# A change to a kernel

A Trainium2 kernel in raw Bass. Each change is traced through the code before it is run; then its result is given, and at the end why.

## The inputs

From the reference program:

~~~python
kernel_name = 'mk_seq_postln_d1_jaxref_r8_f0c93c'
~~~

The reference program's inputs, by name, type and shape:

~~~text
L0_attn_x: float32 [8, 512, 256]
L0_attn_Wq: float32 [16, 256, 16]
L0_attn_bq: float32 [16, 16]
L0_attn_Wk: float32 [16, 256, 16]
L0_attn_bk: float32 [16, 16]
L0_attn_Wv: float32 [16, 256, 16]
L0_attn_bv: float32 [16, 16]
L0_attn_Wo: float32 [256, 256]
L0_attn_bo: float32 [256]
L0_ffn_gate_w: float32 [256, 768]
L0_ffn_up_w: float32 [256, 768]
L0_ffn_down_w: float32 [768, 256]
L0_ffn_gate_scale: float32 [768]
L0_ffn_up_scale: float32 [768]
L0_ffn_down_scale: float32 [256]
~~~

## The kernel

This version passes the check below. Parts that the changes do not touch are left out, as marked.

~~~python
import concourse.bass as bass
from concourse import mybir
from concourse.alu_op_type import AluOpType as ALU
from contextlib import ExitStack
F32 = mybir.dt.float32
F32R = mybir.dt.float32r
BF16 = mybir.dt.bfloat16
FP8 = mybir.dt.float8e4
ACT = mybir.ActivationFunctionType
AX = mybir.AxisListType
def layer(nc, x, xT_in, wq, bq, wk, bk, wv, bv, wo, bo, gate_w, up_w, down_w, gate_s, up_s, down_s, out):
    B, T, C = x.shape
    D = 16
    H = C // D
    HG = 4
    G = H // HG
    P = 128
    TB = T // P
    KC = C // P
    I = gate_w.shape[1]
    IC = I // P
    SCALE = float(D) ** -0.5
    EPS = 1e-5
    NP = 6
    RM, RP = 2, 2 + NP * D
    MG = 5
    RA = RP + -(-P // MG)
    R0 = RP // 32 * 32
    HW = 32
    NCONST = 3
    NLATE = 4
    CONSTS = 8 + 2 * MG
    QC = KC * I // 4
    NQ = 3 * KC * I // QC
    QW = 8 * NQ // 3
    W = B * G
    NU = 10
    NM = 6
    q_scratch = nc.dram_tensor("q_scratch", (H * D, NP, T), BF16, kind="Internal").ap()
    k_scratch = nc.dram_tensor("k_scratch", (H * D, NP, T), BF16, kind="Internal").ap()
    m_scratch = nc.dram_tensor("m_scratch", (G, RM * HG, T), BF16, kind="Internal").ap()
    ctx = ExitStack()
    with ctx:
        def sb(name, shape, dt=F32):
            return ctx.enter_context(nc.sbuf_tensor(name, shape, dt))
        def sem(name):
            return ctx.enter_context(nc.semaphore(name))
        ident = sb("ident", [P, P])
        ident_bf = sb("ident_bf", [P, P], BF16)
# ... lines 50 to 52 left out
        b_v, b_o, s_down = sb("b_v", [P, C]), sb("b_o", [P, C]), sb("s_down", [P, C])
# ... lines 54 to 62 left out
        mask_q, mask_k = sb("mask_q", [P, P], BF16), sb("mask_k", [P, P], BF16)
# ... lines 64 to 75 left out
        def carve(cols, dt=F32):
            return place[0].enter_context(nc.sbuf_tensor(next(names), [P, cols], dt))[:, :]
# ... lines 78 to 80 left out
        q_st = carve(H * T, BF16).rearrange("p (g h t) -> p g h t", g=G, h=HG)
        k_st = carve(H * T, BF16).rearrange("p (g h t) -> p g h t", g=G, h=HG)
        v_st = carve(2 * TB * H * HW).rearrange("p (z b h w) -> p z b h w", z=2, b=TB, h=H)
        nmax = carve(TB * HG).rearrange("p (b h) -> p b h", b=TB)
        mpart = carve(TB * 2 * HG, BF16).rearrange("p (b a h) -> p b a h", b=TB, a=2)
        mrow = carve(T, BF16)
        probs = carve(NU * T).rearrange("p (u t) -> p u t", u=NU)
        yT = carve(T)
        rsum = carve(TB * HG).rearrange("p (b h) -> p b h", b=TB)
# ... lines 90 to 99 left out
        ps = ctx.enter_context(nc.psum_tensor("ps", [P, 8, T], F32))
        MX, TM, YB, MB = 2, 5, 6, 7
        max_bf = ps[:, TM, :].bitcast(BF16)
        GATE, UP, DOWN = (2, 3, 0), (4, 5, 1), 6
        LAST = (6, 7, 2, 4)
        resid_v = resid[:, :].rearrange("p (n b c) -> p n b c", n=B, b=TB)
        means_v = means[:, :].rearrange("p (n b) -> p n b", n=B)
        rstd_v = rstd[:, :].rearrange("p (n b) -> p n b", n=B)
        q_in, k_in, bias_in = sem("q_in"), sem("k_in"), sem("bias_in")
        const_in, late_in = sem("const_in"), sem("late_in")
        warm_ready, act_warmed, zeros_loaded = sem("warm_ready"), sem("act_warmed"), sem("zeros_loaded")
        pool_const = sem("pool_const")
        mask_filled, mask_filled_late = sem("mask_filled"), sem("mask_filled_late")
# ... lines 113 to 122 left out
        max_full, max_taken = sem("max_full"), sem("max_taken")
        mhi_ready, mpart_ready = sem("mhi_ready"), sem("mpart_ready")
        mT_full, mT_out = sem("mT_full"), sem("mT_out")
        mrow_stored = [sem(f"mrow_stored{g}") for g in range(G)]
        mrow_loaded = [sem(f"mrow_loaded{g}") for g in range(G)]
        st_full, exp_done = sem("st_full"), sem("exp_done")
        masked = sem("masked")
# ... lines 130 to 146 left out
        def wait(eng, s, value):
            if value > 0:
                eng.wait_ge(s, value)
        ONES = 1.0019378662109375
        def fill_mask(eng, stack, rows, g):
            return eng.tensor_copy(stack[R0:RA, g:g + 2].rearrange("p g h (b t) -> p (g h b) t", b=TB),
                                   rows[R0:RA, :].unsqueeze(1).to_broadcast([RA - R0, 2 * HG * TB, P]))
        block = ctx.enter_context(nc.Block())
        MAXIMA = ((3, (0, 1)), (2, (0, 1)), (3, (2, 3)), (2, (2, 3)), (1, (0, 1, 2, 3)), (0, (0, 1, 2, 3)))
        def max_cols(u, h):
            i, heads = MAXIMA[u]
            at = (h - heads[0]) * (T if i > 1 else P * (i + 1))
            return MX + 2 * (u % 2) + at // T, at % T
        def prob_cols(j, h):
            return ((h, 0), (HG + h, 0), (2 * HG + h // 2, 2 * P * (h % 2)), (HG + h, 3 * P))[j]
        def groups_done(n, t):
            return NU * (G * n + 2 * t + 2)
        def attention_over(eng):
            for s, count in [(st_full, NU * W), (max_full, NM * W), (pv_done, 2 * W), (mT_full, W),
                             (late_in, 16 * NLATE)]:
                eng.wait_ge(s, count)
            for k in range(4):
                eng.wait_ge(part_stored[k], 48 * B)
                eng.wait_ge(lo_ready[k], B)
                eng.wait_ge(mrow_stored[k], 16 * B)
        @block.sync
        def _(sp):
            def store_parts(n, k):
                dst = (q_scratch if k % 2 == 0 else k_scratch)[P * (k // 2):P * (k // 2) + P]
                for g in (2 * (k // 2), 2 * (k // 2) + 1):
                    wait(sp, stack_loaded[g], n * 48 - 16)
                sp.wait_ge(mid_ready[k], n + 1)
                if k % 2 == 0:
                    sp.dma_start(dst[:, 0:3, :], part[:, k, 0:1, :].to_broadcast([P, 3, T])).then_inc(part_stored[k], 16)
                    sp.dma_start(dst[:, 3:5, :], part[:, k, 1:2, :].to_broadcast([P, 2, T])).then_inc(part_stored[k], 16)
                    sp.wait_ge(lo_ready[k], n + 1)
                    sp.dma_start(dst[:, 5:6, :], part[:, k, 2:3, :]).then_inc(part_stored[k], 16)
                else:
                    sp.dma_start(dst[:, 3:5, :], part[:, k, 0:2, :]).then_inc(part_stored[k], 16)
                    sp.dma_start(dst[:, 5:6, :], part[:, k, 0:1, :]).then_inc(part_stored[k], 16)
                    sp.wait_ge(lo_ready[k], n + 1)
                    sp.dma_start(dst[:, 0:3, :], part[:, k, :, :]).then_inc(part_stored[k], 16)
            def load_stack(n, g):
                t = g // 2
                if n:
                    sp.wait_ge(st_full, NU * (G * (n - 1) + g + 1))
                sp.wait_ge(part_stored[2 * t], (n + 1) * 48)
                sp.wait_ge(part_stored[2 * t + 1], (n + 1) * 48)
                rows = slice(64 * g, 64 * g + 64)
                sp.dma_start(q_st[RM:RP, g], q_scratch[rows].rearrange("(h d) a t -> (d a) h t", d=D)).then_inc(stack_loaded[g], 16)
                sp.dma_start(k_st[RM:RP, g], k_scratch[rows].rearrange("(h d) a t -> (d a) h t", d=D)).then_inc(stack_loaded[g], 16)
                if n:
                    sp.dma_start(q_st[0:RM, g], zero_rows[:, :].unsqueeze(1).to_broadcast([RM, HG, T])).then_inc(stack_loaded[g], 16)
            def store_mrow(n, g):
                sp.wait_ge(mT_out, n * G + g + 1)
                sp.dma_start(m_scratch[g], mrow[0:RM * HG, :]).then_inc(mrow_stored[g], 16)
            def load_mrow(n, g):
                sp.wait_ge(mrow_stored[g], (n + 1) * 16)
                sp.dma_start(q_st[0:RM, g], m_scratch[g].rearrange("(a h) t -> a h t", h=HG)).then_inc(mrow_loaded[g], 16)
            def load_xT(n):
                wait(sp, v_full, 2 * (n - 1))
                wait(sp, qk_full, 4 * (n - 1))
                sp.dma_start(xT[:, n % 2], xT_in[n]).then_inc(xT_loaded[n % 2], 16)
            def load_x(n):
                sp.dma_start(resid_v[:, n], x[n].rearrange("(b p) c -> p b c", p=P)).then_inc(x_loaded[n % 2], 16)
            def load_raw(m):
                w, q = ((gate_w, KC), (up_w, KC), (down_w, IC))[m]
                sp.dma_start(w_raw[m][:].rearrange("p (k n) -> p k n", k=q),
                             w.rearrange("(k p) n -> p k n", p=P)).then_inc(w_loaded[m], 16)
            load_xT(0)
            for dst, src in ((b_q, bq), (b_k, bk)):
                sp.dma_start(dst[:], src).then_inc(bias_in, 16)
            sp.wait_ge(dve_const, 1)
            sp.dma_start(q_st[0:RM].rearrange("p g h t -> p (g h) t"),
                         zero_rows[:, :].unsqueeze(1).to_broadcast([RM, G * HG, T])).then_inc(zeros_loaded, 16)
            sp.dma_start(w_v[:], wv.rearrange("(k p) n -> p k n", p=P)).then_inc(const_in, 16)
            for dst, src in ((b_v, bv), (b_o, bo)):
                sp.dma_start(dst[:], src.partition_broadcast(P)).then_inc(const_in, 16)
            load_xT(1)
            store_parts(0, 0)
            sp.wait_ge(lo_ready[1], 1)
            sp.dma_start(k_scratch[0:P, 0:3, :], part[:, 1, :, :]).then_inc(part_stored[1], 16)
            sp.wait_ge(mask_filled, 2)
            load_stack(0, 0)
            load_stack(0, 1)
            store_parts(0, 2)
            store_parts(0, 3)
            sp.wait_ge(mask_filled_late, 3)
            load_stack(0, 2)
            load_raw(0)
            load_x(0)
            for n in range(B):
                nxt = n + 1 < B
                load_stack(n, 3)
                store_mrow(n, 1)
                load_mrow(n, 1)
                if n == 0:
                    load_raw(1)
                    sp.dma_start(w_o[:], wo.rearrange("(k p) n -> p k n", p=P)).then_inc(late_in, 16)
                    sp.dma_start(s_down[:], down_s.partition_broadcast(P)).then_inc(late_in, 16)
                    for dst, src in ((s_gate, gate_s), (s_up, up_s)):
                        sp.dma_start(dst[:], src).then_inc(late_in, 16)
                if nxt:
                    load_x(n + 1)
                    store_parts(n + 1, 0)
                    store_parts(n + 1, 1)
                store_mrow(n, 2)
                load_mrow(n, 2)
                if n == 0:
                    load_raw(2)
                if nxt:
                    load_stack(n + 1, 0)
                    load_stack(n + 1, 1)
                store_mrow(n, 3)
                load_mrow(n, 3)
                if nxt:
                    store_parts(n + 1, 2)
# ... lines 264 to 279 left out
        def _(pool):
# ... lines 281 to 286 left out
            def refill(tile, fill, compare, base, pattern, channel):
                pool.wait_ge(pool_const, done[0])
                pool.affine_select(out=tile, in_=tile, compare_op=compare, fill=fill, base=base,
                                   pattern=pattern, channel_multiplier=channel).then_inc(pool_const, 1)
                done[0] += 1
# ... lines 292 to 297 left out
            refill(ident[:], 1.0, ALU.not_equal, 0, [[-1, P]], 1)
            assert done[0] == CONSTS
            pool.memset(k_st[0:RM, 2:G].rearrange("p g h t -> p (g h t)").bitcast(F32), ONES).then_inc(mask_filled_late, 1)
            pool.wait_ge(pool_const, CONSTS)
            for stack, rows in ((q_st, mask_q), (k_st, mask_k)):
                fill_mask(pool, stack, rows, 2).then_inc(mask_filled_late, 1)
            def add_bias(n):
                pool.wait_ge(x_loaded[n % 2], (n // 2 + 1) * 16)
                if n == 0:
                    pool.wait_ge(const_in, 16 * NCONST)
                r = resid_v[:, n]
                pool.tensor_tensor(r, r, b_o[:].unsqueeze(1).to_broadcast([P, TB, C]), ALU.add).then_inc(xb_ready, 1)
            def lo_part(n, k):
                pool.wait_ge(mid_ready[k], n + 1)
                pool.tensor_tensor(part[:, k, 2, :], rest[:, k % 2, :], part[:, k, 1, :], ALU.subtract).then_inc(lo_ready[k], 1)
            def mask_units(w, first, last, blocks, pattern):
                pool.wait_ge(exp_done, NU * w + last + 1)
                pool.affine_select(out=blocks, in_=blocks, compare_op=ALU.is_ge, fill=0.0, base=0,
                                   pattern=[*pattern, [1, P]], channel_multiplier=-1).then_inc(masked, 1)
            def take_rstd(n):
                pool.wait_ge(veps_ready, n + 1)
                pool.tensor_tensor(rstd_v[:, n], veps[:], half[:], ALU.pow).then_inc(rstd_ready, 1)
            add_bias(0)
            for n in range(B):
                for g in range(G):
                    w, split = G * n + g, n + 1 < B and g in (0, 2)
                    mask_units(w, 0, 3, probs[:, 0:HG, 0:P], [[0, HG]])
                    if split:
                        lo_part(n + 1, g)
                    if g == 1 and n + 1 < B:
                        add_bias(n + 1)
                    mask_units(w, 4, 7, probs[:, HG:2 * HG, 0:P], [[0, HG]])
                    mask_units(w, 4, 7, probs[:, HG:2 * HG, 3 * P:T], [[0, HG]])
                    mask_units(w, 8, 9, probs[:, 2 * HG:NU, :].rearrange("p u (v t) -> p (u v) t", v=2)[:, :, 0:P], [[0, HG]])
# ... lines 332 to 336 left out
            def f_lo(n, par, ic):
                pool.wait_ge(fhi_ready, n * IC + ic + 1)
                pool.tensor_tensor(f_l[:, par, ic, :], f_full[:, ic % 3, :], f_h[:, par, ic, :].bitcast(F32),
                                   ALU.subtract).then_inc(flo_ready, 1)
            def take_rstd2(n):
                pool.wait_ge(veps2_ready, n + 1)
                pool.tensor_tensor(rstd2[:], veps2[:], half[:], ALU.pow).then_inc(rstd2_ready, 1)
# ... lines 344 to 355 left out
        def _(act):
            def hi_part(n, k, bank=MB):
                bias = (b_q if k % 2 == 0 else b_k)[:, k // 2:k // 2 + 1]
                wait(act, part_stored[k], n * 48)
                act.wait_ge(qk_full, n * 4 + k + 1)
                act.activation(part[:, k, 0, :], ps[:, bank, :], ACT.Identity, bias=bias).then_inc(hi_ready, 1)
            def mid_part(n, k, src=None):
                act.wait_ge(rest_ready, n * 4 + k + 1)
                act.activation(part[:, k, 1, :], rest[:, k % 2, :] if src is None else src, ACT.Copy).then_inc(mid_ready[k], 1)
            def empty_mT(w):
                act.wait_ge(mT_full, w + 1)
                if w:
                    act.wait_ge(mrow_stored[(w - 1) % G], ((w - 1) // G + 1) * 16)
                act.activation(mrow[0:RM * HG, :], max_bf[0:RM * HG, 0:T], ACT.Copy).then_inc(mT_out, 1)
            def empty_ynT(n, c, bank=TM):
                act.wait_ge(ynT_full, n * 2 + c + 1)
                wait(act, o_full, n * 2)
                act.activation(ynT[:, c, :], ps[:, bank, :], ACT.Copy).then_inc(ynT_out, 1)
            def exps(w, u):
                act.wait_ge(st_full, NU * w + u + 1)
                if u == 0:
                    wait(act, pv_done, 2 * (w - 1) + 1)
                if u == HG:
                    wait(act, pv_done, 2 * (w - 1) + 2)
                act.activation(probs[:, u, :], ps[:, u % 2, :], ACT.Exp, scale=SCALE).then_inc(exp_done, 1)
            def empty_y(w):
                act.wait_ge(pv_done, 2 * w + 2)
                wait(act, yt_full, w)
                act.activation(yT, ps[:, YB, :], ACT.Copy).then_inc(yT_out, 1)
            def h_hi(n, par, c, bank):
                act.wait_ge(t_full, n * 2 + c + 1)
                wait(act, gu_full, (n - 1) * IC)
                act.activation(hT_h[:, par, c, :], ps[:, bank, :], ACT.Copy).then_inc(hhi_ready, 1)
# ... lines 389 to 398 left out
            act.wait_ge(mid_ready[1], 1)
            act.dma_start(dst[:, 3:5, :], part[:, 1, 0:2, :]).then_inc(part_stored[1], 16)
            act.dma_start(dst[:, 5:6, :], part[:, 1, 0:1, :]).then_inc(part_stored[1], 16)
            for m in (2, 3):
                hi_part(0, m, MX + m)
            for m in (2, 3):
                mid_part(0, m, probs[:, m, :])
            empty_mT(0)
            act.wait_ge(mT_out, 1)
            act.dma_start(m_scratch[0], mrow[0:RM * HG, :]).then_inc(mrow_stored[0], 16)
            act.wait_ge(mrow_stored[0], 16)
            act.dma_start(q_st[0:RM, 0], m_scratch[0].rearrange("(a h) t -> a h t", h=HG)).then_inc(mrow_loaded[0], 16)
            for n in range(B):
                for g in range(G):
                    w, split, last_n = G * n + g, n + 1 < B and g in (0, 2), n == B - 1
# ... lines 414 to 449 left out
            def silu(n, ic):
                act.wait_ge(gu_full, n * IC + ic + 1)
                wait(act, f_ready, n * IC + ic - 2)
                act.activation(sgate[:, ic % 3, :], ps[:, GATE[ic % 3], :], ACT.Silu, scale=s_gate[:, ic:ic + 1]).then_inc(sg_ready, 1)
            def f_hi(n, par, ic):
                act.wait_ge(f_ready, n * IC + ic + 1)
                wait(act, down_full, (n - 1) * 2)
                act.activation(f_h[:, par, ic, :], f_full[:, ic % 3, :], ACT.Copy).then_inc(fhi_ready, 1)
# ... lines 458 to 469 left out
        def _(dve):
            dve.memset(zero_rows[:], 0.0).then_inc(dve_const, 1)
            dve.memset(warm[:], 0.0).then_inc(warm_ready, 1)
            dve.memset(k_st[0:RM, 0:2].rearrange("p g h t -> p (g h t)").bitcast(F32), ONES).then_inc(dve_const, 1)
            dve.wait_ge(pool_const, 5 + MG)
            fill_mask(dve, q_st, mask_q, 0).then_inc(mask_filled, 1)
            dve.wait_ge(pool_const, 6 + 2 * MG)
            fill_mask(dve, k_st, mask_k, 0).then_inc(mask_filled, 1)
            def first_rest(k):
                dve.wait_ge(hi_ready, k + 1)
                dve.scalar_tensor_tensor(probs[:, k, :], ps[:, MX + k, :], (b_q, b_k)[k % 2][:, k // 2:k // 2 + 1],
                                         part[:, k, 0, :], ALU.add, ALU.subtract).then_inc(rest_ready, 1)
            def first_lo(k):
                dve.wait_ge(mid_ready[k], 1)
                dve.tensor_tensor(part[:, k, 2, :], probs[:, k, :], part[:, k, 1, :], ALU.subtract).then_inc(lo_ready[k], 1)
            def rest_part(n, k):
                if n > 1 or k > 1:
                    dve.wait_ge(lo_ready[(k + 2) % 4], n if k < 2 else n + 1)
                dve.wait_ge(hi_ready, n * 4 + k + 1)
                dve.scalar_tensor_tensor(rest[:, k % 2, :], ps[:, MB, :], (b_q, b_k)[k % 2][:, k // 2:k // 2 + 1],
                                         part[:, k, 0, :], ALU.add, ALU.subtract).then_inc(rest_ready, 1)
            def quantize(q):
                m, op = q // QW, q % QW
                c0, step = QC * (op // 8), op % 8
                w = w_raw[m][:, c0:c0 + QC]
                to = (w_gate, w_up, w_down)[m][:, :, :].rearrange("p k n -> p (k n)")[:, c0:c0 + QC]
                if op == 0:
                    dve.wait_ge(w_loaded[m], 16)
                wait(dve, quant, q)
                if step == 0:
                    d = dve.tensor_scalar(qa[:], w, 240.0, -240.0, ALU.min, ALU.max, saturate=False)
                elif step == 1:
                    d = dve.tensor_scalar(q_t[:], w, 0.5, 240.0, ALU.mult, ALU.min)
                elif step == 2:
                    d = dve.tensor_scalar(qb[:], q_t[:], -240.0, None, ALU.max, saturate=False)
                elif step == 3:
                    d = dve.scalar_tensor_tensor(q_d[:], qb[:], 2.0, qa[:], ALU.mult, ALU.subtract)
                elif step == 4:
                    d = dve.tensor_scalar(q_t[:], qb[:], 1.5e36, 0.0, ALU.mult, ALU.mult)
                elif step == 5:
                    d = dve.tensor_scalar(q_d[:], q_d[:], 1.5 * 2 ** 27, -1.5 * 2 ** 27, ALU.add, ALU.add)
                elif step == 6:
                    d = dve.tensor_tensor(q_t[:], q_t[:], qa[:], ALU.add)
                else:
                    d = dve.tensor_tensor(to, q_t[:], q_d[:], ALU.add)
                d.then_inc(quant, 1)
            def take_max(w, u):
                i, heads = MAXIMA[u]
                bank = MX + 2 * (u % 2)
                dve.wait_ge(max_full, NM * w + u + 1)
                if u == 0:
                    wait(dve, mpart_ready, w)
                if i > 1:
                    src = ps[:, bank:bank + 2, 0:P * (i + 1)]
                elif i == 1:
                    src = ps[:, bank:bank + 2, :].rearrange("p b (h t) -> p (b h) t", h=2)
                else:
                    src = ps[:, bank, :].rearrange("p (h t) -> p h t", h=HG)
                dve.tensor_reduce(nmax[:, i, heads[0]:heads[-1] + 1], src, AX.X, ALU.max, negate=True).then_inc(max_taken, 1)
            def split_max(w):
                dve.wait_ge(max_taken, NM * w + NM)
                wait(dve, mT_full, w)
                dve.tensor_copy(mpart[:, :, 0, :], nmax).then_inc(mhi_ready, 1)
                dve.wait_ge(mhi_ready, w + 1)
                dve.tensor_tensor(mpart[:, :, 1, :], nmax, mpart[:, :, 0, :], ALU.subtract).then_inc(mpart_ready, 1)
            def normalize_y(w):
                n, g = w // G, w % G
                y = ps[:, YB, :].rearrange("p (b h w) -> p b h w", b=TB, h=HG)
                dve.wait_ge(yt_full, w + 1)
                wait(dve, yn_ready, w)
                dve.reciprocal(rsum, y[:, :, :, D]).then_inc(sum_ready, 1)
                dve.wait_ge(sum_ready, w + 1)
                wait(dve, ynT_full, n * 2)
                dve.tensor_tensor(yn[:, :, HG * D * g:HG * D * (g + 1)].rearrange("p b (h d) -> p b h d", h=HG),
                                  y[:, :, :, 0:D], rsum.unsqueeze(3).to_broadcast([P, TB, HG, D]), ALU.mult).then_inc(yn_ready, 1)
            def empty_v(n, v, bank=MB):
                dve.wait_ge(v_full, n * 2 + v + 1)
                wait(dve, pv_done, 2 * G * (n - 1))
                dve.tensor_tensor(v_st[:, n % 2, 2 * v:2 * v + 2, :, 0:D],
                                  ps[:, bank, :].rearrange("p (b h d) -> p b h d", b=2, h=H),
                                  b_v[:].rearrange("p (h d) -> p h d", d=D).unsqueeze(1).to_broadcast([P, 2, H, D]),
                                  ALU.add).then_inc(v_out, 1)
            def empty_o(n, v):
                dve.wait_ge(o_full, n * 2 + v + 1)
                dve.wait_ge(xb_ready, n + 1)
                r = resid_v[:, n, 2 * v:2 * v + 2, :]
                dve.tensor_tensor(r, ps[:, MB, :].rearrange("p (b c) -> p b c", b=2), r, ALU.add).then_inc(o_out, 1)
            def take_stats(n, tb):
                dve.wait_ge(o_out, n * 2 + 2)
                if tb == 0:
                    wait(dve, mom_copied, n)
                dve.bn_stats(stats[:, tb, :], resid_v[:, n, tb, :]).then_inc(st1_ready, 1)
            def take_moments(n):
                dve.wait_ge(st1_ready, (n + 1) * TB)
                for tb in range(TB):
                    dve.bn_aggr(moments[:, tb, :], stats[:, tb, :]).then_inc(mom_ready, 1)
                wait(dve, rstd_ready, n)
                dve.wait_ge(mom_ready, (n + 1) * TB)
                dve.tensor_scalar(veps[:], moments[:, :, 1], EPS, None, ALU.add).then_inc(veps_ready, 1)
                dve.tensor_copy(means_v[:, n], moments[:, :, 0]).then_inc(mom_copied, 1)
            def norm_in(n):
                dve.wait_ge(rstd_ready, n + 1)
                dve.wait_ge(mom_copied, n + 1)
                for tb in range(TB):
                    r = resid_v[:, n, tb, :]
                    dve.tensor_scalar(r, r, means_v[:, n, tb:tb + 1], rstd_v[:, n, tb:tb + 1],
                                      ALU.subtract, ALU.mult).then_inc(h_ready, 1)
            def h_lo(n, par, c, bank):
                dve.wait_ge(hhi_ready, n * 2 + c + 1)
                dve.tensor_tensor(hT_l[:, par, c, :], ps[:, bank, :], hT_h[:, par, c, :].bitcast(F32), ALU.subtract).then_inc(hlo_ready, 1)
            for k in (0, 2):
                first_rest(k)
                first_rest(k + 1)
                first_lo(k)
                first_lo(k + 1)
            for z in range(2):
                dve.memset(v_st[:, z, :, :, D:HW], 0.0).then_inc(dve_const, 1)
                dve.wait_ge(dve_const, 2 * z + 3)
                dve.memset(v_st[:, z, :, :, D:D + 1], 1.0).then_inc(dve_const, 1)
            dve.wait_ge(const_in, 16 * NCONST)
            empty_v(0, 0, YB)
            empty_v(0, 1, MB)
            for w in range(2):
                for u in range(NM):
                    take_max(w, u)
                split_max(w)
            for n in range(B):
                for g in range(G):
                    w = G * n + g
                    more, split, last_n = w + 2 < W, n + 1 < B and g in (0, 2), n == B - 1
                    if more:
                        take_max(w + 2, 0)
                    quantize(3 * w)
                    if split:
                        rest_part(n + 1, g)
                    if g == 1 and n:
# ... lines 606 to 621 left out
                        h_lo(g - 2, g - 2, 1, MB)
                    if w:
                        normalize_y(w - 1)
                    quantize(3 * w + 1)
                    if more:
                        take_max(w + 2, 3)
                    if g == 3 and n:
# ... lines 629 to 632 left out
                        empty_o(n - 1, 1)
                    if g == 3 and n + 1 < B:
                        empty_v(n + 1, 1)
                    quantize(3 * w + 2)
                    if more:
                        take_max(w + 2, 4)
                        take_max(w + 2, 5)
                        split_max(w + 2)
                    if last_n and g == 1:
                        norm_in(0)
                        norm_in(1)
            normalize_y(W - 1)
            attention_over(dve)
            def fuse(n, ic):
                dve.wait_ge(sg_ready, n * IC + ic + 1)
                wait(dve, flo_ready, n * IC + ic - 2)
                dve.scalar_tensor_tensor(f_full[:, ic % 3, :], ps[:, UP[ic % 3], :], s_up[:, ic:ic + 1],
                                         sgate[:, ic % 3, :], ALU.mult, ALU.mult).then_inc(f_ready, 1)
# ... lines 651 to 663 left out
            def out_stats(n, v):
                wait(dve, mom2_ready, n * TB)
                dve.wait_ge(ysum_ready, n * 2 + v + 1)
                for tb in (2 * v, 2 * v + 1):
                    dve.bn_stats(stats[:, tb, :], y_sum[:, tb, :]).then_inc(st2_ready, 1)
            def out_moments(n):
                dve.wait_ge(st2_ready, (n + 1) * TB)
                for tb in range(TB):
                    dve.bn_aggr(moments2[:, tb, :], stats[:, tb, :]).then_inc(mom2_ready, 1)
                dve.wait_ge(mom2_ready, (n + 1) * TB)
                dve.tensor_scalar(veps2[:], moments2[:, :, 1], EPS, None, ALU.add).then_inc(veps2_ready, 1)
            def norm_out(n):
                dve.wait_ge(rstd2_ready, n + 1)
                wait(dve, stored, n * 16)
                for tb in range(TB):
                    dve.tensor_scalar(y_out[:, tb, :], y_sum[:, tb, :], moments2[:, tb, 0:1], rstd2[:, tb:tb + 1],
                                      ALU.subtract, ALU.mult).then_inc(y_ready, 1)
# ... lines 681 to 720 left out
        def _(pe):
            OUT = {"qk": (rest_ready, 4), "v": (v_out, 2), "ynT": (ynT_out, 2), "o": (o_out, 2), "hT": (hlo_ready, 2)}
            last = [None]
            def take_bank(n, kind, idx):
                if last[0] is not None:
                    ln, lkind, lidx = last[0]
                    s_out, per = OUT[lkind]
                    pe.wait_ge(s_out, ln * per + lidx + 1)
                last[0] = (n, kind, idx)
            def halves(half):
                return range(2) if half is None else (half,)
            def project_qk(n, k, half=None, bank=MB):
                if not half:
                    if bank == MB:
                        take_bank(n, "qk", k)
                    pe.wait_ge(xT_loaded[n % 2], (n // 2 + 1) * 16)
                wt, t = (w_q, w_k)[k % 2], k // 2
                for c in halves(half):
                    m = pe.matmul(ps[:, bank, :], wt[:, c, P * t:P * t + P], xT[:, n % 2, c, :], start=c == 0, stop=c == KC - 1)
                if half != 0:
                    m.then_inc(qk_full, 1)
            def project(half, v, xs, weights, full_sem, bank=MB):
# ... lines 743 to 747 left out
                if half != 0:
                    m.then_inc(full_sem, 1)
            def project_v(n, v, half=None, bank=MB):
                if not half and bank == MB:
                    take_bank(n, "v", v)
                project(half, v, xT[:, n % 2], w_v, v_full, bank)
            def transpose_max(w):
                pe.wait_ge(mpart_ready, w + 1)
                if w >= G and w % G in (1, 2):
                    pe.wait_ge(ynT_out, 2 * (w // G - 1) + w % G)
                for i in range(TB):
                    m = pe.transpose(max_bf[0:RM * HG, P * i:P * i + P], mpart[:, i].rearrange("p a h -> p (a h)"), ident_bf[:])
                m.then_inc(mT_full, 1)
            def transpose_y(w):
                pe.wait_ge(yT_out, w + 1)
                for tb in range(TB):
                    m = pe.transpose(ps[:, YB, P * tb:P * tb + P], yT[:, P * tb:P * tb + P], ident[:])
                m.then_inc(yt_full, 1)
# ... lines 766 to 774 left out
            def project_o(n, v, half=None):
                if not half:
                    take_bank(n, "o", v)
                    if n == 0:
                        pe.wait_ge(late_in, 16 * NLATE)
                    pe.wait_ge(ynT_out, (n + 1) * 2)
                project(half, v, ynT, w_o, o_full)
            def scores_max(w, u):
                i, heads = MAXIMA[u]
                g, q = w % G, slice(P * i, P * i + P)
                if u == 0:
                    if w == 2:
                        pe.wait_ge(mask_filled_late, 3)
                    pe.wait_ge(stack_loaded[g], (w // G + 1) * 48 - 16)
                wait(pe, max_taken, NM * w + u - 1)
                if u == 1:
                    wait(pe, mT_out, w)
                for h in heads:
                    bank, c0 = max_cols(u, h)
                    if i:
                        pe.matmul(ps[:, bank, c0:c0 + P * i], q_st[0:RP, g, h, q], k_st[0:RP, g, h, 0:P * i], start=True, stop=True)
                    m = pe.matmul(ps[:, bank, c0 + P * i:c0 + P * i + P], q_st[0:RA, g, h, q], k_st[0:RA, g, h, q], start=True, stop=True)
                m.then_inc(max_full, 1)
            def scores(w, u):
                g = w % G
                if u == 0:
                    pe.wait_ge(mrow_loaded[g], (w // G + 1) * 16)
                wait(pe, exp_done, NU * w + u - 1)
                if u < HG:
                    parts = ((u, 0, 0),)
                elif u < 2 * HG:
                    parts = ((u - HG, 1, 0), (u - HG, 3, 3 * P))
                else:
                    parts = ((2 * (u - 2 * HG), 2, 0), (2 * (u - 2 * HG) + 1, 2, 2 * P))
                for h, j, c0 in parts:
                    m = pe.matmul(ps[:, u % 2, c0:c0 + T - P * j], k_st[0:RP, g, h, P * j:P * j + P], q_st[0:RP, g, h, P * j:T],
                                  start=True, stop=True)
                m.then_inc(st_full, 1)
            def attend(w, j):
                g = w % G
                for h in range(HG):
                    u, c0 = prob_cols(j, h)
                    m = pe.matmul(ps[HW * h:HW * h + HW, YB, P * j:T], v_st[:, (w // G) % 2, j, HG * g + h, :],
                                  probs[:, u, c0:c0 + T - P * j], start=j == 0, stop=j == TB - 1)
                return m
            def attend_first(w):
                pe.wait_ge(masked, 4 * w + 1)
                wait(pe, yn_ready, w)
                pe.wait_ge(v_out, 2 * (w // G) + 2)
                attend(w, 0).then_inc(pv_done, 1)
            def attend_rest(w):
                pe.wait_ge(masked, 4 * w + 4)
                attend(w, 1)
                attend(w, 2)
                attend(w, 3).then_inc(pv_done, 1)
            def transpose_h(n, c, bank):
                for tb in range(TB):
                    m = pe.transpose(ps[:, bank, P * tb:P * tb + P], resid_v[:, n, tb, P * c:P * c + P], ident[:])
                m.then_inc(t_full, 1)
            def first_hT(n, c):
                take_bank(n, "hT", c)
                pe.wait_ge(h_ready, (n + 1) * TB)
                transpose_h(n, c, MB)
            def keep_warm(count):
                for _ in range(count):
                    pe.matmul(ps[:, 1, :], warm[:, 0:P], warm[:], start=True, stop=True)
# ... lines 841 to 845 left out
            for k in range(1, 4):
                project_qk(0, k, None, MX + k)
            pe.wait_ge(const_in, 16 * NCONST)
            project_v(0, 0, None, YB)
            project_v(0, 1, None, MB)
            last[0] = (0, "v", 1)
            keep_warm(4)
            pe.wait_ge(pool_const, CONSTS)
            pe.wait_ge(dve_const, 6)
            pe.wait_ge(zeros_loaded, 16)
            pe.wait_ge(mask_filled, 2)
            pe.wait_ge(rest_ready, 4)
            for u in range(NM):
                scores_max(0, u)
                if u:
                    keep_warm(2)
            scores_max(1, 0)
            transpose_max(0)
            for u in range(1, NM):
                scores_max(1, u)
                keep_warm(2)
            def work(n, g, i, half):
                if n + 1 < B and g in (0, 2):
                    project_qk(n + 1, g + i, half)
                elif n and g == 1:
                    project_o(n - 1, i, half)
                elif n + 1 < B and g == 3:
                    project_v(n + 1, i, half)
                elif n + 1 == B and g > 1 and half == 0:
                    first_hT(g - 2, i)
            for n in range(B):
                for g in range(G):
                    w = G * n + g
                    more = w + 2 < W
                    scores(w, 0)
                    work(n, g, 0, 0)
                    scores(w, 1)
                    work(n, g, 0, 1)
                    scores(w, 2)
                    if more:
                        scores_max(w + 2, 0)
# ... lines 887 to 920 left out
            def make_hT(n):
                pe.wait_ge(h_ready, (n + 1) * TB)
                wait(pe, down_out, (n - 1) * 2)
                for c in range(KC):
                    transpose_h(n, c, DOWN + c)
# ... lines 926 to 938 left out
                def one(tb, ic, o):
                    for f in (f_h, f_l):
                        m = pe.matmul(o, f[:, par, ic, P * tb:P * tb + P], w_down[:, ic, :],
                                      start=ic == 0 and f is f_h, stop=ic == IC - 1 and f is f_l)
                    return m
# ... lines 944 to 987 left out
def kernel(**inputs):
# ... lines 989 to 1004 left out
    args = [nc.dram_tensor("in_" + n, a[n].shape, mb.dt.from_np(a[n].dtype), kind="ExternalInput").ap() for n in names]
    out = nc.dram_tensor("out", a["attn_x"].shape, mb.dt.float32, kind="ExternalOutput").ap()
# ... lines 1007 to 1010 left out
~~~

## The check

Each version is built for the chip and then run in the instruction-level simulator with its race detector on. The run must end, and the outputs must be finite and agree with the reference within bounds. A version can fail by a data race, a semaphore race, a deadlock, NaN or inf, wrong values, a read of memory that it has not written, or a refusal by the build. The simulator fills memory that was never written with NaN and refuses most reads of bytes that still belong to an earlier tile. The race detector takes semaphore waits and drains, with what follows from them, as order. Queue order serves between TensorE's matmuls and transposes, except in the row-tile case below; on another engine it does not order a compute instruction's write after an earlier compute instruction's read, whatever the distance. It also counts as data races, when nothing orders them, two engines on one PSUM bank and 32-partition quadrant, reads included; two matmuls from different row tiles of one tiling mode into one bank and quadrant; and two Pool instructions in which different Q7 cores both read or both write the same 16 partitions, the cores being counted from each operand's start partition. A wait on an engine's compute instruction covers its earlier compute instructions. Most reads of SBUF or PSUM bytes last written under another tensor's name are refused, padding included.

## Change 1, to the kernel above

~~~diff
--- before.py
+++ after.py
@@ -27,8 +27,8 @@
     RA = RP + -(-P // MG)
     R0 = RP // 32 * 32
     HW = 32
-    NCONST = 3
-    NLATE = 4
+    NCONST = 2
+    NLATE = 5
     CONSTS = 8 + 2 * MG
     QC = KC * I // 4
     NQ = 3 * KC * I // QC
@@ -38,7 +38,7 @@
     NM = 6
     q_scratch = nc.dram_tensor("q_scratch", (H * D, NP, T), BF16, kind="Internal").ap()
     k_scratch = nc.dram_tensor("k_scratch", (H * D, NP, T), BF16, kind="Internal").ap()
-    m_scratch = nc.dram_tensor("m_scratch", (G, RM * HG, T), BF16, kind="Internal").ap()
+    m_scratch = nc.dram_tensor("m_scratch", (G, TB, RM, HG, P), BF16, kind="Internal").ap()
     ctx = ExitStack()
     with ctx:
         def sb(name, shape, dt=F32):
@@ -83,7 +83,7 @@
         v_st = carve(2 * TB * H * HW).rearrange("p (z b h w) -> p z b h w", z=2, b=TB, h=H)
         nmax = carve(TB * HG).rearrange("p (b h) -> p b h", b=TB)
         mpart = carve(TB * 2 * HG, BF16).rearrange("p (b a h) -> p b a h", b=TB, a=2)
-        mrow = carve(T, BF16)
+        mrow = carve(P, BF16)
         probs = carve(NU * T).rearrange("p (u t) -> p u t", u=NU)
         yT = carve(T)
         rsum = carve(TB * HG).rearrange("p (b h) -> p b h", b=TB)
@@ -100,6 +100,7 @@
         ps = ctx.enter_context(nc.psum_tensor("ps", [P, 8, T], F32))
         MX, TM, YB, MB = 2, 5, 6, 7
         max_bf = ps[:, TM, :].bitcast(BF16)
+        row_halves = [ps[0:RM, bank, :].bitcast(BF16) for bank in (0, YB)]
         GATE, UP, DOWN = (2, 3, 0), (4, 5, 1), 6
         LAST = (6, 7, 2, 4)
         resid_v = resid[:, :].rearrange("p (n b c) -> p n b c", n=B, b=TB)
@@ -123,6 +124,7 @@
         max_full, max_taken = sem("max_full"), sem("max_taken")
         mhi_ready, mpart_ready = sem("mhi_ready"), sem("mpart_ready")
         mT_full, mT_out = sem("mT_full"), sem("mT_out")
+        rows_full, rows_out = sem("rows_full"), sem("rows_out")
         mrow_stored = [sem(f"mrow_stored{g}") for g in range(G)]
         mrow_loaded = [sem(f"mrow_loaded{g}") for g in range(G)]
         st_full, exp_done = sem("st_full"), sem("exp_done")
@@ -168,7 +170,7 @@
             for k in range(4):
                 eng.wait_ge(part_stored[k], 48 * B)
                 eng.wait_ge(lo_ready[k], B)
-                eng.wait_ge(mrow_stored[k], 16 * B)
+                eng.wait_ge(mrow_stored[k], 16 * (B if k else B - 1))
         @block.sync
         def _(sp):
             def store_parts(n, k):
@@ -199,10 +201,11 @@
                     sp.dma_start(q_st[0:RM, g], zero_rows[:, :].unsqueeze(1).to_broadcast([RM, HG, T])).then_inc(stack_loaded[g], 16)
             def store_mrow(n, g):
                 sp.wait_ge(mT_out, n * G + g + 1)
-                sp.dma_start(m_scratch[g], mrow[0:RM * HG, :]).then_inc(mrow_stored[g], 16)
+                sp.dma_start(m_scratch[g].rearrange("i a h p -> (i a h) p"), mrow[0:TB * RM * HG, :]).then_inc(mrow_stored[g], 16)
             def load_mrow(n, g):
-                sp.wait_ge(mrow_stored[g], (n + 1) * 16)
-                sp.dma_start(q_st[0:RM, g], m_scratch[g].rearrange("(a h) t -> a h t", h=HG)).then_inc(mrow_loaded[g], 16)
+                sp.wait_ge(mrow_stored[g], (n + 1 if g else n) * 16)
+                sp.dma_start(q_st[0:RM, g].rearrange("a h (i p) -> a h i p", i=TB),
+                             m_scratch[g].rearrange("i a h p -> a h i p")).then_inc(mrow_loaded[g], 16)
             def load_xT(n):
                 wait(sp, v_full, 2 * (n - 1))
                 wait(sp, qk_full, 4 * (n - 1))
@@ -220,43 +223,42 @@
             sp.dma_start(q_st[0:RM].rearrange("p g h t -> p (g h) t"),
                          zero_rows[:, :].unsqueeze(1).to_broadcast([RM, G * HG, T])).then_inc(zeros_loaded, 16)
             sp.dma_start(w_v[:], wv.rearrange("(k p) n -> p k n", p=P)).then_inc(const_in, 16)
-            for dst, src in ((b_v, bv), (b_o, bo)):
-                sp.dma_start(dst[:], src.partition_broadcast(P)).then_inc(const_in, 16)
-            load_xT(1)
+            sp.dma_start(b_v[:], bv.partition_broadcast(P)).then_inc(const_in, 16)
             store_parts(0, 0)
             sp.wait_ge(lo_ready[1], 1)
             sp.dma_start(k_scratch[0:P, 0:3, :], part[:, 1, :, :]).then_inc(part_stored[1], 16)
-            sp.wait_ge(mask_filled, 2)
+            sp.wait_ge(mask_filled, 3)
             load_stack(0, 0)
             load_stack(0, 1)
+            load_xT(1)
             store_parts(0, 2)
             store_parts(0, 3)
-            sp.wait_ge(mask_filled_late, 3)
+            sp.wait_ge(mask_filled, 4)
             load_stack(0, 2)
-            load_raw(0)
-            load_x(0)
             for n in range(B):
                 nxt = n + 1 < B
                 load_stack(n, 3)
                 store_mrow(n, 1)
                 load_mrow(n, 1)
                 if n == 0:
-                    load_raw(1)
                     sp.dma_start(w_o[:], wo.rearrange("(k p) n -> p k n", p=P)).then_inc(late_in, 16)
-                    sp.dma_start(s_down[:], down_s.partition_broadcast(P)).then_inc(late_in, 16)
+                    for dst, src in ((b_o, bo), (s_down, down_s)):
+                        sp.dma_start(dst[:], src.partition_broadcast(P)).then_inc(late_in, 16)
                     for dst, src in ((s_gate, gate_s), (s_up, up_s)):
                         sp.dma_start(dst[:], src).then_inc(late_in, 16)
+                    load_x(0)
+                    load_raw(0)
                 if nxt:
                     load_x(n + 1)
                     store_parts(n + 1, 0)
                     store_parts(n + 1, 1)
                 store_mrow(n, 2)
                 load_mrow(n, 2)
-                if n == 0:
-                    load_raw(2)
                 if nxt:
                     load_stack(n + 1, 0)
                     load_stack(n + 1, 1)
+                if n in (1, 3):
+                    load_raw((n + 1) // 2)
                 store_mrow(n, 3)
                 load_mrow(n, 3)
                 if nxt:
@@ -298,13 +300,10 @@
             refill(ident[:], 1.0, ALU.not_equal, 0, [[-1, P]], 1)
             assert done[0] == CONSTS
             pool.memset(k_st[0:RM, 2:G].rearrange("p g h t -> p (g h t)").bitcast(F32), ONES).then_inc(mask_filled_late, 1)
-            pool.wait_ge(pool_const, CONSTS)
-            for stack, rows in ((q_st, mask_q), (k_st, mask_k)):
-                fill_mask(pool, stack, rows, 2).then_inc(mask_filled_late, 1)
             def add_bias(n):
                 pool.wait_ge(x_loaded[n % 2], (n // 2 + 1) * 16)
                 if n == 0:
-                    pool.wait_ge(const_in, 16 * NCONST)
+                    pool.wait_ge(late_in, 16 * NLATE)
                 r = resid_v[:, n]
                 pool.tensor_tensor(r, r, b_o[:].unsqueeze(1).to_broadcast([P, TB, C]), ALU.add).then_inc(xb_ready, 1)
             def lo_part(n, k):
@@ -317,15 +316,14 @@
             def take_rstd(n):
                 pool.wait_ge(veps_ready, n + 1)
                 pool.tensor_tensor(rstd_v[:, n], veps[:], half[:], ALU.pow).then_inc(rstd_ready, 1)
-            add_bias(0)
             for n in range(B):
                 for g in range(G):
                     w, split = G * n + g, n + 1 < B and g in (0, 2)
                     mask_units(w, 0, 3, probs[:, 0:HG, 0:P], [[0, HG]])
                     if split:
                         lo_part(n + 1, g)
-                    if g == 1 and n + 1 < B:
-                        add_bias(n + 1)
+                    if g == 1:
+                        add_bias(n)
                     mask_units(w, 4, 7, probs[:, HG:2 * HG, 0:P], [[0, HG]])
                     mask_units(w, 4, 7, probs[:, HG:2 * HG, 3 * P:T], [[0, HG]])
                     mask_units(w, 8, 9, probs[:, 2 * HG:NU, :].rearrange("p u (v t) -> p (u v) t", v=2)[:, :, 0:P], [[0, HG]])
@@ -364,9 +362,9 @@
                 act.activation(part[:, k, 1, :], rest[:, k % 2, :] if src is None else src, ACT.Copy).then_inc(mid_ready[k], 1)
             def empty_mT(w):
                 act.wait_ge(mT_full, w + 1)
-                if w:
-                    act.wait_ge(mrow_stored[(w - 1) % G], ((w - 1) // G + 1) * 16)
-                act.activation(mrow[0:RM * HG, :], max_bf[0:RM * HG, 0:T], ACT.Copy).then_inc(mT_out, 1)
+                v = w - 1
+                wait(act, mrow_stored[v % G], (v // G + 1 if v % G else v // G) * 16)
+                act.activation(mrow[0:TB * RM * HG, :], max_bf[0:TB * RM * HG, 0:P], ACT.Copy).then_inc(mT_out, 1)
             def empty_ynT(n, c, bank=TM):
                 act.wait_ge(ynT_full, n * 2 + c + 1)
                 wait(act, o_full, n * 2)
@@ -403,11 +401,8 @@
                 hi_part(0, m, MX + m)
             for m in (2, 3):
                 mid_part(0, m, probs[:, m, :])
-            empty_mT(0)
-            act.wait_ge(mT_out, 1)
-            act.dma_start(m_scratch[0], mrow[0:RM * HG, :]).then_inc(mrow_stored[0], 16)
-            act.wait_ge(mrow_stored[0], 16)
-            act.dma_start(q_st[0:RM, 0], m_scratch[0].rearrange("(a h) t -> a h t", h=HG)).then_inc(mrow_loaded[0], 16)
+            act.wait_ge(rows_full, 1)
+            act.activation(q_st[0:RM, 0, 0:2, :].rearrange("a h t -> a (h t)"), row_halves[0], ACT.Copy).then_inc(mT_out, 1)
             for n in range(B):
                 for g in range(G):
                     w, split, last_n = G * n + g, n + 1 < B and g in (0, 2), n == B - 1
@@ -472,9 +467,8 @@
             dve.memset(warm[:], 0.0).then_inc(warm_ready, 1)
             dve.memset(k_st[0:RM, 0:2].rearrange("p g h t -> p (g h t)").bitcast(F32), ONES).then_inc(dve_const, 1)
             dve.wait_ge(pool_const, 5 + MG)
-            fill_mask(dve, q_st, mask_q, 0).then_inc(mask_filled, 1)
-            dve.wait_ge(pool_const, 6 + 2 * MG)
-            fill_mask(dve, k_st, mask_k, 0).then_inc(mask_filled, 1)
+            for g in (0, 2):
+                fill_mask(dve, q_st, mask_q, g).then_inc(mask_filled, 1)
             def first_rest(k):
                 dve.wait_ge(hi_ready, k + 1)
                 dve.scalar_tensor_tensor(probs[:, k, :], ps[:, MX + k, :], (b_q, b_k)[k % 2][:, k // 2:k // 2 + 1],
@@ -582,6 +576,8 @@
                 first_rest(k + 1)
                 first_lo(k)
                 first_lo(k + 1)
+                dve.wait_ge(pool_const, 6 + 2 * MG)
+                fill_mask(dve, k_st, mask_k, k).then_inc(mask_filled, 1)
             for z in range(2):
                 dve.memset(v_st[:, z, :, :, D:HW], 0.0).then_inc(dve_const, 1)
                 dve.wait_ge(dve_const, 2 * z + 3)
@@ -592,6 +588,9 @@
             for w in range(2):
                 for u in range(NM):
                     take_max(w, u)
+                    if w and u == 0:
+                        dve.wait_ge(mT_full, 1)
+                        dve.tensor_copy(q_st[0:RM, 0, 2:4, :].rearrange("a h t -> a (h t)"), row_halves[1]).then_inc(rows_out, 1)
                 split_max(w)
             for n in range(B):
                 for g in range(G):
@@ -599,7 +598,8 @@
                     more, split, last_n = w + 2 < W, n + 1 < B and g in (0, 2), n == B - 1
                     if more:
                         take_max(w + 2, 0)
-                    quantize(3 * w)
+                    if w > 1:
+                        quantize(3 * (w - 2))
                     if split:
                         rest_part(n + 1, g)
                     if g == 1 and n:
@@ -622,7 +622,8 @@
                         h_lo(g - 2, g - 2, 1, MB)
                     if w:
                         normalize_y(w - 1)
-                    quantize(3 * w + 1)
+                    if w > 1:
+                        quantize(3 * (w - 2) + 1)
                     if more:
                         take_max(w + 2, 3)
                     if g == 3 and n:
@@ -633,11 +634,15 @@
                         empty_o(n - 1, 1)
                     if g == 3 and n + 1 < B:
                         empty_v(n + 1, 1)
-                    quantize(3 * w + 2)
+                    if w > 1:
+                        quantize(3 * (w - 2) + 2)
                     if more:
                         take_max(w + 2, 4)
                         take_max(w + 2, 5)
                         split_max(w + 2)
+                    else:
+                        for q in range(3):
+                            quantize(3 * W - 6 + 3 * (w + 2 - W) + q)
                     if last_n and g == 1:
                         norm_in(0)
                         norm_in(1)
@@ -755,9 +760,14 @@
                 pe.wait_ge(mpart_ready, w + 1)
                 if w >= G and w % G in (1, 2):
                     pe.wait_ge(ynT_out, 2 * (w // G - 1) + w % G)
-                for i in range(TB):
-                    m = pe.transpose(max_bf[0:RM * HG, P * i:P * i + P], mpart[:, i].rearrange("p a h -> p (a h)"), ident_bf[:])
-                m.then_inc(mT_full, 1)
+                pe.transpose(max_bf[0:TB * RM * HG, 0:P], mpart.rearrange("p i a h -> p (i a h)"), ident_bf[:]).then_inc(mT_full, 1)
+            def first_rows():
+                pe.wait_ge(mpart_ready, 1)
+                for v in range(2):
+                    for h in range(2):
+                        for i in range(TB):
+                            m = pe.transpose(row_halves[v][:, T * h + P * i:T * h + P * i + P], mpart[:, i, :, 2 * v + h], ident_bf[:])
+                    m.then_inc(mT_full if v else rows_full, 1)
             def transpose_y(w):
                 pe.wait_ge(yT_out, w + 1)
                 for tb in range(TB):
@@ -784,11 +794,12 @@
                 g, q = w % G, slice(P * i, P * i + P)
                 if u == 0:
                     if w == 2:
-                        pe.wait_ge(mask_filled_late, 3)
+                        pe.wait_ge(mask_filled_late, 1)
+                        pe.wait_ge(mask_filled, 4)
                     pe.wait_ge(stack_loaded[g], (w // G + 1) * 48 - 16)
                 wait(pe, max_taken, NM * w + u - 1)
-                if u == 1:
-                    wait(pe, mT_out, w)
+                if u == 1 and w > 1:
+                    pe.wait_ge(mT_out, w)
                 for h in heads:
                     bank, c0 = max_cols(u, h)
                     if i:
@@ -797,8 +808,11 @@
                 m.then_inc(max_full, 1)
             def scores(w, u):
                 g = w % G
-                if u == 0:
-                    pe.wait_ge(mrow_loaded[g], (w // G + 1) * 16)
+                if w == 0 and u == 0:
+                    pe.wait_ge(mT_out, 1)
+                    pe.wait_ge(rows_out, 1)
+                elif u == 0:
+                    pe.wait_ge(mrow_loaded[g], (w // G + 1 if g else w // G) * 16)
                 wait(pe, exp_done, NU * w + u - 1)
                 if u < HG:
                     parts = ((u, 0, 0),)
@@ -849,21 +863,16 @@
             project_v(0, 0, None, YB)
             project_v(0, 1, None, MB)
             last[0] = (0, "v", 1)
-            keep_warm(4)
+            keep_warm(12)
             pe.wait_ge(pool_const, CONSTS)
             pe.wait_ge(dve_const, 6)
             pe.wait_ge(zeros_loaded, 16)
-            pe.wait_ge(mask_filled, 2)
+            pe.wait_ge(mask_filled, 3)
             pe.wait_ge(rest_ready, 4)
             for u in range(NM):
                 scores_max(0, u)
                 if u:
                     keep_warm(2)
-            scores_max(1, 0)
-            transpose_max(0)
-            for u in range(1, NM):
-                scores_max(1, u)
-                keep_warm(2)
             def work(n, g, i, half):
                 if n + 1 < B and g in (0, 2):
                     project_qk(n + 1, g + i, half)
@@ -873,14 +882,27 @@
                     project_v(n + 1, i, half)
                 elif n + 1 == B and g > 1 and half == 0:
                     first_hT(g - 2, i)
+            scores_max(1, 0)
+            first_rows()
+            scores_max(1, 1)
+            keep_warm(2)
+            scores_max(1, 2)
+            scores(0, 0)
+            work(0, 0, 0, 0)
+            scores_max(1, 3)
+            scores(0, 1)
+            work(0, 0, 0, 1)
+            scores_max(1, 4)
+            scores_max(1, 5)
             for n in range(B):
                 for g in range(G):
                     w = G * n + g
                     more = w + 2 < W
-                    scores(w, 0)
-                    work(n, g, 0, 0)
-                    scores(w, 1)
-                    work(n, g, 0, 1)
+                    if w:
+                        scores(w, 0)
+                        work(n, g, 0, 0)
+                        scores(w, 1)
+                        work(n, g, 0, 1)
                     scores(w, 2)
                     if more:
                         scores_max(w + 2, 0)
~~~

### Trace

1. The hunks, in order.
- NCONST 3→2, NLATE 4→5. `m_scratch` becomes (G, TB, RM, HG, P). `mrow` shrinks to P columns.
- `row_halves` views PSUM banks 0 and 6, rows 0:2. New semaphores are `rows_full` and `rows_out`. `attention_over` expects B-1 stores for group 0.
- SP: new `store_mrow`/`load_mrow` patterns; `b_o`, `load_xT(1)`, `load_x(0)` and `load_raw` move; `mask_filled` waits become 3 and 4.
- Pool: the mask fills go, and `add_bias` moves to g == 1.
- ACT: `empty_mT` is reshaped, and the first-row DMA pair becomes a copy from bank 0.
- DVE: fills of groups 0 and 2, a copy from bank 6, and `quantize` shifted by two windows with an `else` tail.
- PE: a single `transpose_max`, `first_rows`, altered waits, and scores(0,0) and scores(0,1) interleaved with scores_max(1,*).

2. Sizes. `3 * P` as the last column start gives T=512, TB=4. `qk_full` of 4 per n goes with C=256, so H=16, G=4, HG=4. QC is KC·I/4, so NQ=12, QW=32, and the quantizer has 96 operations. The old loop issued `quantize(3*w)` to `3*w+2`, so 3W=96, W=32, B=8.

3. Counts of const and late loads. `const_in` now gets w_v and b_v, which is 32 = 16·2. `late_in` gets w_o, b_o, s_down, s_gate, s_up, which is 80 = 16·5. `add_bias(0)` reads b_o after waiting on 80. Both totals agree.

4. Mask fills. Does any stack load run before its fill? DVE increments `mask_filled` for q groups 0-1 (1), q groups 2-3 (2), k groups 0-1 after k=0 (3), k groups 2-3 after k=2 (4). `load_stack(0,0)` and (0,1) follow 3, and `load_stack(0,2)` follows 4. The overlapping rows 96-97 are therefore filled first and loaded afterwards. PE waits for 3, then at w=2 for 4 and for `mask_filled_late` 1, the one remaining Pool memset.

5. First rows. Is bank 6 free when `first_rows` writes it? `pe.wait_ge(mpart_ready, 1)` follows `split_max(0)`, which DVE runs after `empty_v(0,0,YB)`, so that read is over. For v=0 the output goes to bank 0 and for v=1 to bank 6, at columns 512h+128i, at most 1023 bf16, one bank. Every run is 128 long and 4-byte aligned, the form for which the Trainium skill's PSUM page says a 2-byte transpose puts each element at its own address. Row a, column 512h+128i+p holds mpart[p,i,a,2v+h], matching q_st[a,0,2v+h].

6. Could the two copies overwrite q_st rows still being read? ACT waits `rows_full` 1 and DVE `mT_full` 1, both after scores_max(0,5) on PE. PE resumes bank 0 in scores(0,0) only after `mT_out` 1 and `rows_out` 1. Bank 6 is next written by attend(0), later on PE. Both copies are closed by those waits.

7. Does the early interleave stall? DVE runs take_max(1,0), waits `mT_full` 1, copies, then goes on. PE runs scores_max(1,0), first_rows, scores_max(1,1) (max_taken 6), scores_max(1,2) (7), scores(0,0), project_qk(1,0) half 0 (v_out 2, xT_loaded[1] 16), scores_max(1,3) (8), (1,4) (9), (1,5) (10). Each number is reached by an earlier DVE operation. scores_max(1,1) writes banks 4 and 5 without an mT_out wait, but nothing was transposed into bank 5 before it. This order moves.

8. Row stores. Transpose row i·8+a·4+h of mpart lands in `mrow[0:32]`, goes to m_scratch[g][i,a,h,:], and is read back as a h i p, which is the same element. Group 0 has stores only for n≥1, so `load_mrow(n,0)` waits 16n, scores(4) waits `mrow_loaded[0]` 16, and empty_mT(5), with v=4, waits 16. empty_mT(1) has v=0 and waits for nothing, rightly, since mrow was never used before. The SP line that stores group 0 lies in left-out lines.

9. `add_bias` and x semaphores. add_bias(m) waits x_loaded[m%2]; can load_x(m+2) meet that wait? It is issued after `mT_out` 4m+6, which needs split_max(4m+5) on DVE in window 4m+3. That comes after normalize_y(4m+2), hence after Pool masked window 4m+2, past add_bias(m) in window 4m+1. The wait is ordered.

10. `quantize`, the first trips. Windows 0 and 1 do nothing. Window 2 issues q=0,1,2 and window 3 issues 3,4,5. Each call does `wait(dve, quant, q)` and increments `quant` by one, so the count before q must be at least q. Middle trip w=15: q=39,40,41, with count 39 beforehand. load_raw(1) is issued by SP in n=1 and load_raw(2) in n=3, ahead of q=32 (w=12) and q=64 (w=23).

11. The last trips. Does the tail keep the order? `more` is `w + 2 < W`, false at w=30 and w=31. At w=30 the main calls are 3·28 = 84, 85, 86, leaving `quant` at 87. The `else` then calls `quantize(3 * W - 6 + 3 * (w + 2 - W) + q)` = 96-6+0+q = 90, 91, 92.

12. q=90 executes `dve.wait_ge(quant, 90)`. The operations 87, 88, 89 that would lift 87 to 90 are the main calls of w=31 (3·29=87), later on this same DVE queue. In the passing code DVE's own 96 in-order calls supply the whole count, and every printed increment is `d.then_inc(quant, 1)` there. DVE therefore waits on increments that stand behind its own wait. The count was also tested in symbols: 3W-9 is available and 3W-6 required, for any W.

13. What follows: DVE never reaches w=31, so normalize_y(30) and later operations do not run. PE, ACT, Pool and SP eventually stall. The missing step is certain on every schedule.

14. Weighing. The new PSUM row path, the mask counts, the constants and the row stores all close. The quantizer tail issues 90 before 87, and its self-wait cannot be met. No race was found ahead of it. The forecast is a deadlock on DVE in window 30.

Verdict before the run: it deadlocks (chance of passing: 3 in 100).

### Result

The version deadlocked.

~~~text
DeadlockException: Deadlock detected!
simulate(): machine quiescent with 22 timeline(s) still parked — deadlock:
  core 0 I-1032: parked on SemWait { wait: SyncWait { sync_type: semaphore, id: 154, ant_name: Some("exp_done"), wait_mode: sem_ge_imm, wait_value: Some(318), wait_reg: None }, receive_overhead_ns: 35 }
  core 0 I-2271: parked on SemWait { wait: SyncWait { sync_type: semaphore, id: 176, ant_name: Some("t_full"), wait_mode: sem_ge_imm, wait_value: Some(4), wait_reg: None }, receive_overhead_ns: 8 }
  core 0 I-3881: parked on SemWait { wait: SyncWait { sync_type: semaphore, id: 171, ant_name: Some("quant"), wait_mode: sem_ge_imm, wait_value: Some(90), wait_reg: None }, receive_overhead_ns: 7 }
[cut]
~~~

## Trying a fix

Steps 11 and 12 found this fault. I-3881, parked on `quant` at 90, is DVE's own wait in window 30: the tail issues 90 while 87 to 89 stand behind it in window 31. The repair must issue them ascending; placing all six tail calls after window 31's main calls does so. The message is cut.

~~~diff
--- before.py
+++ after.py
@@ -641,7 +641,7 @@
                         take_max(w + 2, 5)
                         split_max(w + 2)
-                    else:
-                        for q in range(3):
-                            quantize(3 * W - 6 + 3 * (w + 2 - W) + q)
+                    elif w + 1 == W:
+                        for q in range(6):
+                            quantize(3 * W - 6 + q)
                     if last_n and g == 1:
                         norm_in(0)
~~~

Window 30 now issues 84 to 86, and window 31 issues 87 to 89 and then 90 to 95, so each wait on `quant` is met and all 96 operations run, still ahead of `normalize_y(W - 1)` and `attention_over(dve)`. No space or count changes. The failed run already reached window 30. The remaining risk is a fault in the closing windows or in the feed-forward part that the deadlock hid, partly in left-out lines. Chance of passing: 88 in 100.

The patched version passed the check.

The run confirms the cause: with the tail calls in ascending order the deadlock is gone and no second fault shows in the simulator, though the patched version was not run on a chip. The patch cures the fault. It gives up the tail's spread over windows 30 and 31, since six calls now stand in window 31. Issuing 87 to 89 in window 30 and raising window 31's main indices would keep it.

## Why change 1 failed

The rule is in the code: every printed increment of `quant` comes from `quantize`, which first waits for its own index, so the calls have to stand in ascending order on DVE's queue. Before the change they ran from 0 to 95 in that order. A chip would hang too: the Trainium skill's PSUM page makes the VectorE queue strict FIFO, and its hang page names unsatisfiable semaphore waits as a cause.

The trace in hindsight. The forecast was right. Steps 11 and 12 decided it, and their sums hold.

Step 13 does not say on which waits PE, ACT, Pool and SP stall. The printed parks include `exp_done` 318 and `t_full` 4. In printed code the first fits `mask_units(31, 4, 7, ...)`, and the second fits `h_hi` with n = 1, c = 1.

Step 7's "Each number is reached by an earlier DVE operation" is too wide: `xT_loaded[1]` 16 is raised by SP's `load_xT(1)`, though no stall follows from it. The group 0 row store of step 8 rests on left-out lines, as it says.

The failing run got as far as waits of window 31, so the early interleave of step 7 did not stall. The patched version passed with the rest unchanged.

To carry over. When a sequence of operations, each waiting for its own index on a counter that only that sequence raises, is shifted across loop trips with extra calls in the tail, list the indices in issue order over the last trips. A complete set of indices is not enough if one is issued ahead of its predecessors on the same queue.
